# A change to a kernel

A Trainium2 kernel in raw Bass. Each change is traced through the code before it is run; then its result is given, and at the end why.

## The inputs

The reference program's inputs, by name, type and shape:

~~~text
x: float32 [8, 128, 256]
ctx_512: float32 [8, 128, 64]
L0_attn_Wq: float32 [256, 256]
L0_attn_bq: float32 [256]
L0_attn_Wk: float32 [256, 256]
L0_attn_bk: float32 [256]
L0_attn_Wv: float32 [256, 256]
L0_attn_bv: float32 [256]
L0_attn_Wo: float32 [256, 256]
L0_attn_bo: float32 [256]
L0_ffn_gate_w: float32 [8, 256]
L0_ffn_W: float32 [256, 256]
L0_ffn_atoms: float32 [64, 2048]
L0_ffn_expert_atom_weights: float32 [8, 64]
L0_ffn_importance: float32 [8, 2048]
L0_ffn_mask_idx: int32 [2048]
L1_attn_Wq: float32 [256, 256]
L1_attn_Wk: float32 [64, 256]
L1_attn_Wv: float32 [64, 256]
L1_attn_Wo: float32 [256, 256]
L1_xattn_Wq: float32 [256, 256]
L1_xattn_Wkv_expand: float32 [512, 64]
L1_xattn_Wout: float32 [256, 256]
L1_ffn_gate_w: float32 [256, 32]
L1_ffn_w_gate: float32 [32, 256, 176]
L1_ffn_w_up: float32 [32, 256, 176]
L1_ffn_w_down: float32 [32, 176, 256]
L1_ffn_sw_gate: float32 [256, 352]
L1_ffn_sw_up: float32 [256, 352]
L1_ffn_sw_down: float32 [352, 256]
~~~

## The kernel

This version passes the check below. Parts that the changes do not touch are left out, as marked.

~~~python
from contextlib import ExitStack
import numpy as np
import concourse.bass as bass
from concourse import mybir
F32 = mybir.dt.float32
F32R = mybir.dt.float32r
BF16 = mybir.dt.bfloat16
I32 = mybir.dt.int32
U32 = mybir.dt.uint32
ALU = mybir.AluOpType
ACT = mybir.ActivationFunctionType
AX = mybir.AxisListType
B, S, D = 8, 128, 256
KT = D // 128
CTX = 64
EPS = 1e-5
MASKED = -1e30
E0, ATOMS, NS = 8, 64, 2048
E1, TOP, MI = 32, 6, 176
# ... lines 20 to 26 stand in the diff
SHARE = 2
SROWS = 128 // SHARE
# ... lines 29 to 34 left out
        self.name, self.causal, self.scale = name, causal, scale
        self.wide = wide
        self.own_kv, self.project, self.rope, self.bias, self.out = own_kv, project, rope, bias, out
# ... lines 38 to 51 left out
        at = kv * COL if self.wide else kv // 4 * (4 * COL + COL // 2) + kv % 4 * COL - kv // 4 * (COL // 2)
# ... lines 53 to 57 left out
def wait_apart(T, eng, sem, value):
    eng.wait_ge(sem, value)
    eng.sem_inc(T.passed, 1)
class Stage:
    def __init__(self, nc, prefix):
        self.nc, self.prefix, self.sems = nc, prefix, []
    def sem(self, name):
        self.sems.append(self.nc.alloc_semaphore(f"{self.prefix}_{name}"))
        return self.sems[-1]
    def __enter__(self):
        return self
    def __exit__(self, *failed):
        if not failed[0]:
            self.nc.clear_and_free_semaphores(self.sems)
            self.nc.all_engine_barrier()
def attention(nc, cfgs, T, F):
    V = B * len(cfgs)
# ... lines 75 to 78 left out
    before = [sum(n[:v]) for v in range(V + 1)]
# ... lines 80 to 97 left out
    with Stage(nc, "at") as stage, ExitStack() as ctx:
        sem = stage.sem
# ... lines 100 to 132 left out
        rstd_done = sem("rstd_done")
        ln_done = sem("ln_done")
# ... lines 135 to 140 stand in the diff
        base_done = sem("base_done")
        base_used = sem("base_used")
# ... lines 143 to 147 left out
        weight_exp = sem("weight_exp")
        f_var_done = sem("f_var_done")
# ... lines 150 to 155 stand in the diff
            if c == hosted(w) - 1 and has(soon):
                return soon, 0
# ... lines 158 to 166 left out
            return t_pair(w, c - 1)
        def vaug(v):
# ... lines 169 to 175 stand in the diff
                sp.dma_start(F.m_re[:, j, :], F.table[j * 128 * 256:(j + 1) * 128 * 256, :]
                             .rearrange("(p r) e -> p (r e)", p=128)).then_inc(table_back, 16)
        @block.tensor
        def _(pe):
            def transpose_x(m):
                if not (has(m) and own[m].project):
                    return
# ... lines 183 to 188 stand in the diff
                    pe.wait_ge(ln_done, m - B + 1)
                pe.sem_inc(T.passed, 1)
                for j in range(KT):
                    last = pe.transpose(PA[:, j * 128:(j + 1) * 128], T.x_all[:, m % B, j * 128:(j + 1) * 128], T.ident[:])
# ... lines 193 to 195 left out
            def project(m):
# ... lines 197 to 213 left out
                for a in range(2):
# ... lines 215 to 218 left out
                    else:
                        last = pe.matmul(PB[:, a * 128:(a + 1) * 128], T.x1_wkv[0:CTX, a * 128:(a + 1) * 128], T.xT[0:CTX, 256:384],
                                         start=True, stop=True)
                last.then_inc(proj_done, 1)
            def project_v(m):
# ... lines 224 to 229 stand in the diff
                else:
                    last = pe.matmul(PA[:, 0:256], T.xT[0:CTX, 256:384], T.x1_wkv[0:CTX, 256:512], start=True, stop=True)
                last.then_inc(vproj_done, 1)
            def transpose_qk(m):
# ... lines 234 to 247 left out
                pe.transpose(PB[:, 0:128], T.qs[m % 2][:, 4, :], T.ident[:]).then_inc(t2_done, 1)
            def scores(v, c, u, r):
                j = 2 * (c % 2) + u
                rows = slice(32 * j, 32 * j + 32)
                first = r == 0 and not own[v].causal
# ... lines 253 to 317 left out
            def transpose_maxima(m):
# ... lines 319 to 322 left out
                pe.transpose(PB[:, 0:128], T.nm[:, :].bitcast(F32), T.ident[:]).then_inc(nmt_done, 1)
            def values(pair):
# ... lines 325 to 333 left out
                for r in range(2):
                    for x in range(4):
                        if cfg.wide:
                            u, kv, slot, first = x // 2, 8 * r + 4 * c + x, 2 * r + x % 2, c == 0 and r == 0
                            quarter, at = kv % 4, kv // 4
                        else:
                            u, kv, slot, first = r, 4 * (c % 2) + 2 * r + c // 2, x, c == 0 and r == 0
# ... lines 341 to 344 left out
            def transpose_pv(m):
# ... lines 346 to 348 left out
                for j in range(4):
                    last = pe.transpose(PV[:, j * 128:(j + 1) * 128], T.pvs[:, j * 128:(j + 1) * 128], T.ident[:])
                last.then_inc(pvt_done, 1)
            def transpose_att(m):
                if not (has(m) and own[m].out):
                    return
# ... lines 355 to 360 stand in the diff
            def project_out(m):
# ... lines 362 to 364 left out
                for j in range(KT):
# ... lines 366 to 371 stand in the diff
                pe.wait_ge(ln_done, B + t + 1)
                if t > 0:
                    pe.wait_ge(base_used, t)
                for j in range(KT):
                    last = pe.transpose(M[:, j * 128:(j + 1) * 128], T.x_all[:, t, j * 128:(j + 1) * 128], T.ident[:])
                last.then_inc(f_xt_done, 1)
            def ffn_base(t):
                if t == B:
                    return
                if t == 0:
                    pe.wait_ge(T.later_loaded, T.later_count)
# ... lines 383 to 387 left out
            def ffn_pair(t, q):
                p = 4 * t + q
                if p == 0:
                    pe.wait_ge(exp_done, 2 * before[FFN_AT])
# ... lines 392 to 412 left out
            for w, c, count in hosts:
# ... lines 414 to 438 left out
                else:
                    values(previous(w, c))
# ... lines 441 to 446 stand in the diff
                if not (has(m) and own[m].project):
# ... lines 448 to 462 left out
            def copy_v(m, cfgs):
# ... lines 464 to 473 left out
                else:
                    if m % B >= 3:
                        act.wait_ge(pv_done, before[m - 2])
                    v = T.c_all[:, m % B, :]
                act.activation(own[m].values(vaug(m))[..., 0:own[m].d], own[m].kv_heads(v), ACT.Copy).then_inc(v_ready, 1)
            def exponentials(pair):
# ... lines 480 to 485 left out
                for u in range(2):
                    act.wait_ge(st_done, 2 * t + u + 1)
                    act.activation(T.pt[2 * (t % 2) + u][:, :], STB[u][:, :], ACT.Exp, scale=own[v].scale).then_inc(exp_done, 1)
            def copy_pv(m):
                if not has(m):
                    return
                act.wait_ge(pv_done, before[m + 1])
                act.activation(T.pvs[:, :], PV[:, :], ACT.Copy).then_inc(pvs_copied, 1)
# ... lines 494 to 498 left out
            def copy_att(m):
# ... lines 500 to 502 left out
                act.activation(T.atT[:], M[:, 0:256], ACT.Copy).then_inc(at_copied, 1)
            def ffn_xt(t):
# ... lines 505 to 511 left out
                act.activation(F.xT[t % 2][:], M[:, 0:256], ACT.Copy).then_inc(f_xt_copied, 1)
            def ffn(w, c):
# ... lines 514 to 516 left out
                elif t is not None and c % 2 == 0:
                    act.wait_ge(f_step, t * STEPS + 3)
# ... lines 519 to 527 stand in the diff
                    copy_pv(unit(w - 1))
# ... lines 529 to 546 left out
        def _(dve):
            def rope(m):
# ... lines 549 to 552 left out
                src = PA[:, 0:320].rearrange("p (h e) -> p h e", e=d)
                cos = T.rope[:, 0:8].unsqueeze(1).broadcast_to([128, 40, 8])
                half = d // 2
                a = T.rope_a[:, :].rearrange("p (h e) -> p h e", e=d)
                r = T.rope_b[:, :].rearrange("p (h e) -> p h e", e=d)
                dve.tensor_tensor(a, src, cos, ALU.mult).then_inc(rope_a, 1)
                for lo in (0, half):
                    sin = T.rope[:, 8 + lo:8 + lo + half].unsqueeze(1).broadcast_to([128, 40, half])
                    dve.tensor_tensor(r[:, :, lo:lo + half], src[:, :, half - lo:d - lo], sin, ALU.mult).then_inc(rope_a, 1)
# ... lines 562 to 565 left out
                dve.tensor_tensor(out, T.rope_a[:, :].rearrange("p (g j z) -> p g j z", g=5, j=4),
                                  T.rope_b[:, :].rearrange("p (g j z) -> p g j z", g=5, j=4), ALU.add).then_inc(staged, 1)
# ... lines 568 to 609 left out
            def split_maxima(m):
# ... lines 611 to 613 left out
                nm = T.nm[:, :].rearrange("p (j r) -> p j r", j=4)
# ... lines 615 to 670 left out
            def choose(t):
# ... lines 672 to 690 left out
                dve.tensor_scalar(F.rw1[:], T.iota[:, 0:E0], F.topf[:, 1:2], F.p1[:], ALU.is_equal, ALU.mult).then_inc(f_step, 1)
                after(10)
                dve.tensor_tensor(F.rw[:], F.rw[:], F.rw1[:], ALU.add).then_inc(f_step, 1)
            def ffn_start(t):
                dve.tensor_tensor(F.acc[:, 0, :], M[:, 0:256], T.x_all[:, t, :], ALU.add).then_inc(base_used, 1)
                dve.wait_ge(base_used, t + 1)
                dve.wait_ge(f_step, t * STEPS + STEPS)
            def ffn_add(t, e):
                if e % 2 == 0:
                    dve.wait_ge(pair_done, t * 4 + (e // 2 + 1))
                if e:
                    dve.wait_ge(added, t * E0 + e)
                dve.scalar_tensor_tensor(F.acc[:, (e + 1) % 2, :], STB[e // 2 % 2][:, (e % 2) * 256:(e % 2 + 1) * 256],
                                         F.rw[:, e:e + 1], F.acc[:, e % 2, :], ALU.mult, ALU.add).then_inc(added, 1)
            def ffn_stats(t):
                dve.wait_ge(added, t * E0 + E0)
# ... lines 707 to 710 left out
                dve.tensor_scalar(F.vare[:], F.mv[:, 1:2], EPS, None, ALU.add).then_inc(f_var_done, 1)
            def ffn_norm(t):
                dve.wait_ge(f_rstd_done, t + 1)
                dve.tensor_scalar(T.x_all[:, t, :], F.acc[:, 0, :], F.mv[:, 0:1], F.rstd[:], ALU.subtract, ALU.mult).then_inc(f_normed, 1)
                dve.wait_ge(f_normed, t + 1)
            def ffn(w, c):
                t = tile_of(w, c)
                if w == FFN_AT - 1 and c in (1, 2):
                    dve.wait_ge(table_back, 16 * KT)
                    j = c - 1
                    dve.tensor_copy(F.m[:, j, :, :], F.m_re[:, j, :].rearrange("p (r e) -> p e r", e=E0)).then_inc(m_ready, 1)
                elif t is not None and c % 2 == 0:
                    if t == 0:
                        dve.wait_ge(m_ready, 2)
                        dve.wait_ge(T.later_loaded, T.later_count)
# ... lines 726 to 731 left out
                elif t is not None:
                    for e in range(E0 // 2, E0):
                        ffn_add(t, e)
# ... lines 735 to 740 stand in the diff
                    split_maxima(unit(w + 1))
                if c == 0:
                    norm(unit(w - 2))
                    rope(unit(w + 2))
# ... lines 745 to 753 left out
                    value_rows(unit(w + 2))
# ... lines 755 to 760 stand in the diff
        def _(pool):
            def stage_qk(m):
# ... lines 763 to 771 left out
                pool.tensor_copy(T.qs[m % 2][:, 4, :].rearrange("p (j z) -> p j z", z=32)[:, :, 0:16],
                                 T.c_all[:, m % B, :].rearrange("p (j z) -> p j z", z=16)).then_inc(staged, 1)
            def rstd(m):
# ... lines 775 to 779 left out
                pool.tensor_tensor(T.rstd[:], T.vare[:], T.half[:], ALU.pow).then_inc(rstd_done, 1)
            def place_entries(t):
                if not 0 <= t < NS // 128:
# ... lines 783 to 790 stand in the diff
            pool.wait_ge(v_cleared, 6)
            wide_cfg, narrow_cfg = ATTN0, CROSS0
            for i in range(3):
                pool.memset(wide_cfg.values(T.vaug_wide[i])[..., wide_cfg.d:wide_cfg.d + 1], 1.0).then_inc(v_ones, 1)
                pool.memset(narrow_cfg.values(T.vaug[i])[..., narrow_cfg.d:narrow_cfg.d + 1], 1.0).then_inc(v_ones, 1)
# ... lines 796 to 807 stand in the diff
                if t is not None and c % 2 == 1:
                    pool.wait_ge(f_var_done, t + 1)
                    pool.tensor_tensor(F.rstd[:], F.vare[:], T.half[:], ALU.pow).then_inc(f_rstd_done, 1)
class Memory:
    def __init__(self, nc, start, end):
        self.nc, self.at, self.end = nc, start, end
    def __call__(self, name, shape, dt=F32):
        size = int(np.prod(shape[1:])) * (2 if dt == BF16 else 4)
        size = (size + 31) // 32 * 32
        assert self.at + size <= self.end, f"{name} does not fit: {self.at + size} > {self.end}"
        t = self.nc.alloc_sbuf_tensor_at(name, list(shape), dt, offset=self.at)
        self.at += size
        return t
class Tensors:
    pass
def flat(x_all, t):
    return x_all[:, bass.ds(t, 1), :].rearrange("p a c -> p (a c)")
def ktiles(w):
# ... lines 826 to 962 stand in the diff
        xt_done = sem("xt_done")
# ... lines 964 to 984 left out
        block = ctx.enter_context(nc.Block())
        tr, gu, share, logits, table = banks[0:2], banks[2:4], banks[4:6], banks[6], banks[7]
        @block.gpsimd
        def _(pool):
            def add_share(t):
                if t == 0:
                    pool.wait_ge(x_stored, 16)
                pool.wait_ge(share_ready, t + 1)
                pool.tensor_tensor(T.x_all[:, t, :], T.x_all[:, t, :], G.share[t % 2][:], ALU.add).then_inc(shared, 1)
            pool.memset(T.wd[64:128, 0:UNITS - LOW, :, :].rearrange("p u j n -> p (u j n)"), 0.0).then_inc(T.high_cleared, 1)
            pool.wait_ge(T.high_cleared, 1)
            for v in range(2 * B):
                pool.wait_ge(sil_ready, v + 1)
                pool.tensor_tensor(G.h[v % 2][:], G.sil[v % 2][:], G.up[v % 2][:], ALU.mult).then_inc(h_ready, 1)
                if v % 2 == 1 and v > 1:
                    add_share(v // 2 - 1)
            add_share(B - 1)
        @block.sync
        def _(sp):
            sp.dma_start(G.x_rows.rearrange("(t p) c -> p t c", p=128), T.x_all[:]).then_inc(x_stored, 16)
            sp.wait_ge(T.high_cleared, 1)
            T.high_count = load_units(a, T, range(LOW, UNITS), sp, T.high_loaded)
            sp.wait_ge(x_stored, 16)
        @block.tensor
        def _(pe):
# ... lines 1010 to 1078 left out
        def _(act):
# ... lines 1080 to 1106 left out
        def _(dve):
# ... lines 1108 to 1124 left out
            lower = T.lower[:].rearrange("p (g h) -> p g h", g=GROUPS).unsqueeze(1).broadcast_to([128, B, GROUPS, GROUPS])
# ... lines 1126 to 1152 left out
            src = 0
            for shift in (1, 2, 4, 8, 16):
                then(dve.tensor_tensor(G.upto[1 - src][:, 16:48], G.upto[src][:, 16:48], G.upto[src][:, 16 - shift:48 - shift], ALU.add))
                src = 1 - src
# ... lines 1157 to 1198 left out
def load_units(a, T, units, eng, sem):
    lo, hi = max(units.start - 2, 0), units.stop - 2
    at, end = lo + 2, hi + 2
# ... lines 1202 to 1215 left out
def experts(nc, a, T, G, banks):
    with Stage(nc, "e") as stage, ExitStack() as ctx:
        sem = stage.sem
# ... lines 1219 to 1231 left out
        block = ctx.enter_context(nc.Block())
# ... lines 1233 to 1241 left out
        def _(pool):
            def step(c):
                n = c + 5
                if has(n):
                    if n >= 4:
                        pool.wait_ge(xt_done, n - 3)
                    pool.indirect_dma_start(G.xg[n % 4][:], None, G.x_rows[:, :],
                                            bass.IndirectOffsetOnAxis(ap=G.x_row[:, n:n + 1], axis=0)).then_inc(gathered[n % 4], 16)
                n = c - 1
                if has(n):
                    pool.wait_ge(out_ready, n + 1)
                    pool.indirect_dma_start(G.out_rows[:, :], bass.IndirectOffsetOnAxis(ap=G.out_row[:, n:n + 1], axis=0),
                                            G.og[n % 4][:], None).then_inc(scattered[n % 4], 16)
            in_order(step)
            for par in range(4):
                pool.wait_ge(scattered[par], SLOTS // 4 * 16)
        @block.tensor
        def _(pe):
# ... lines 1260 to 1263 left out
            def step(c):
# ... lines 1265 to 1274 left out
                if has(n):
# ... lines 1276 to 1279 left out
                    for j in range(KT):
                        lower = T.wgu[:, bass.ds(unit[n], 1), j, :].rearrange("p a n -> p (a n)")
# ... lines 1282 to 1294 left out
                if has(n):
# ... lines 1296 to 1299 left out
                    for j in range(2):
                        lower = T.wd[:, bass.ds(unit[n] * -1 + (UNITS - 1), 1), j, :].rearrange("p a n -> p (a n)")
# ... lines 1302 to 1312 left out
        def _(act):
            def step(c):
                n = c + 2
                if has(n):
                    act.wait_ge(xt_done, n + 1)
                    act.activation(G.xgT[n % 2][:], trx[n % 2][:, 0:D], ACT.Copy).then_inc(xt_copied, 1)
                n = c + 1
                if has(n):
                    act.wait_ge(gu_done, n + 1)
                    act.activation(G.sil[n % 2][:], gu[n % 2][:, 0:MI], ACT.Silu).then_inc(sil_ready, 1)
                n = c
                if has(n):
                    act.wait_ge(tr_done, n + 1)
                    act.activation(G.hT[n % 2][0:MH, :], trh[n % 2][0:MH, 0:256], ACT.Copy).then_inc(ht_ready, 1)
                n = c + 3
                if has(n):
                    if n >= 2:
                        act.wait_ge(gu_done, n - 1)
                    unit = act.value_load(G.unit[0:1, SHARE * n + 1:SHARE * n + 2], min_val=0, max_val=UNITS - 1)
                    act.activation(G.wgu[n % 2][:], T.wgu[:, bass.ds(unit, 1), :, :].rearrange("p a k n -> p (a k) n"), ACT.Copy).then_inc(wgu_ready, 1)
            act.wait_ge(T.low_loaded, T.low_count)
            act.wait_ge(T.high_loaded, T.high_count)
            in_order(step)
        @block.vector
        def _(dve):
            def step(c):
                n = c + 1
                if has(n):
                    dve.wait_ge(sil_ready, n + 1)
                    dve.tensor_tensor(G.h[n % 2][:], gu[n % 2][:, MI:2 * MI], G.sil[n % 2][:], ALU.mult).then_inc(h_ready, 1)
                n = c - 1
                if has(n):
                    dve.wait_ge(down_done, n + 1)
                    if n >= 4:
                        dve.wait_ge(scattered[n % 4], landed(n, 1))
                    dve.tensor_copy(G.og[n % 4][:], down_bank[n % 2][:, 0:D]).then_inc(out_ready, 1)
                n = c + 1
                if has(n):
                    if n >= 2:
                        dve.wait_ge(down_done, n - 1)
                    unit = dve.value_load(G.unit[0:1, SHARE * n + 1:SHARE * n + 2], min_val=0, max_val=UNITS - 1)
                    dve.tensor_copy(G.wd[n % 2][:], T.wd[:, bass.ds(unit * -1 + (UNITS - 1), 1), :, :].rearrange("p a k n -> p (a k) n")).then_inc(wd_ready, 1)
            dve.wait_ge(T.low_loaded, T.low_count)
            dve.wait_ge(T.high_loaded, T.high_count)
            in_order(step)
def combine(nc, T, G, out):
    with Stage(nc, "c") as stage, ExitStack() as ctx:
        sem = stage.sem
        loaded = [sem(f"loaded{t}") for t in range(B)]
# ... lines 1362 to 1365 left out
        block = ctx.enter_context(nc.Block())
# ... lines 1367 to 1369 left out
        def _(act):
            for t in range(1, B, 2):
                act.dma_start(G.y[:, t, :, :], entries[t]).then_inc(loaded[t], 16)
        @block.gpsimd
        def _(pool):
            pool.wait_ge(res, sums + B + 1)
            pool.tensor_tensor(G.rstd[:], G.vare[:], T.half[:, 0:1].broadcast_to([128, B]), ALU.pow).then_inc(rstd_done, 1)
        @block.sync
        def _(sp):
            for t in range(0, B, 2):
                sp.dma_start(G.y[:, t, :, :], entries[t]).then_inc(loaded[t], 16)
            for t in range(B):
                sp.wait_ge(res, sums + B + 1 + t + 1)
                sp.dma_start(out[t, :, :], T.x_all[:, t, :]).then_inc(stored, 16)
            sp.wait_ge(stored, 16 * B)
        @block.vector
        def _(dve):
            done = 0
            for pair in range(B // 2):
                for k in range(TOP):
                    for t in (2 * pair, 2 * pair + 1):
                        if k == 0:
                            dve.wait_ge(loaded[t], 16)
                        else:
                            dve.wait_ge(res, done - 1)
                        dve.scalar_tensor_tensor(T.x_all[:, t, :], G.y[:, t, k, :], G.w[:, t, k:k + 1], T.x_all[:, t, :],
                                                 ALU.mult, ALU.add).then_inc(res, 1)
                        done += 1
            for t in range(B):
                dve.wait_ge(res, sums)
                dve.bn_stats(G.stats[:, t, :], T.x_all[:, t, :]).then_inc(stat, 1)
            for t in range(B):
                dve.wait_ge(stat, t + 1)
                dve.bn_aggr(G.mv[:, t, :], G.stats[:, t, :]).then_inc(res, 1)
            dve.wait_ge(res, sums + B)
            dve.tensor_scalar(G.vare[:], G.mv[:, :, 1], EPS, None, ALU.add).then_inc(res, 1)
            dve.wait_ge(rstd_done, 1)
            for t in range(B):
                dve.tensor_scalar(T.x_all[:, t, :], T.x_all[:, t, :], G.mv[:, t, 0:1], G.rstd[:, t:t + 1],
                                  ALU.subtract, ALU.mult).then_inc(res, 1)
def decoder(nc, a, out):
    with ExitStack() as ctx:
        T, F, G = Tensors(), Tensors(), Tensors()
        banks = [ctx.enter_context(nc.psum_tensor(f"bank{i}", [128, 512], F32)) for i in range(8)]
        T.SB, T.STB, T.PV, T.PA, T.PB, T.M = banks[0:2], banks[2:4], banks[4], banks[5], banks[6], banks[7]
        start = (nc.sbuf_base + 31) // 32 * 32
        end = nc.sbuf_usable_end // 32 * 32
        weights = UNITS * (2 * KT * MI + 2 * D) * 4
        keep = Memory(nc, start, end - weights)
        units = Memory(nc, end - weights, end)
        T.wgu = units("wgu", [128, UNITS, KT, 2 * MI])
        middle = units.at
        T.wd = units("wd", [128, UNITS, 2, D])
        T.x_all = keep("x_all", [128, B, D])
        T.ident = keep("ident", [128, 128])
        T.half = keep("half", [128, 1])
        T.iota = keep("iota", [128, E1])
        T.lower = keep("lower", [128, GROUPS * GROUPS])
        T.row, T.columns_bf = keep("row", [128, 2]), keep("columns_bf", [128, 128], BF16)
        T.spare = keep("spare", [128, SLOTS])
        T.before_bf, T.ones_bf = keep("before_bf", [128, 128], BF16), keep("ones_bf", [128, 128], BF16)
        T.f1_gate = keep("f1_gate", [128, KT, E1])
        T.rstd, T.vare = keep("rstd", [128, 1]), keep("vare", [128, 1])
        T.stats, T.mv = keep("stats", [128, 6]), keep("mv", [128, 2])
        kept = keep.at
        BF, first = BF16, keep.at
# ... lines 1436 to 1441 left out
        G.part = keep("g_part", [128, B, TOP, E1])
        keep.at = onehots_end = max(keep.at, onehots.at)
# ... lines 1444 to 1447 left out
        G.before, G.tied = keep("g_before", [128, B, GROUPS, GROUPS]), keep("g_tied", [128, B, GROUPS, GROUPS])
# ... lines 1449 to 1467 left out
        G.wd = [behind_hit("g_wd0", [128, 2, D]), Memory(nc, scores_at, scores_at + 2 * D * 4)("g_wd1", [128, 2, D])]
# ... lines 1469 to 1471 left out
        shared_start = middle - (UNITS - LOW) * KT * 2 * MI * 4
        shared_end = middle + (UNITS - LOW) * 2 * D * 4
        early = Memory(nc, kept, end - weights)
        at = Memory(nc, shared_start, shared_end)
        T.before, T.columns = early("before", [128, 128]), early("columns", [128, 128])
        T.masks, T.kinds, T.rope = early("masks", [128, 256]), early("kinds", [128, 4]), early("rope", [128, 16])
        T.rounds, T.sel = early("rounds", [128, 12]), early("sel", [128, 12, 128], F32R)
        T.c_all = early("c_all", [128, B, CTX])
        T.ident_bf = early("ident_bf", [128, 128], BF16)
        T.mask_qk, T.mask_kq = early("mask_qk", [128, 512], BF16), early("mask_kq", [128, 512], BF16)
        T.b_q, T.b_kk, T.b_k, T.b_v, T.b_o = early("b_q", [128, 2]), early("b_kk", [128, 2]), early("b_k", [128, 2, 2]), early("b_v", [128, 256]), early("b_o", [128, 256])
        T.a0_wqk, T.a0_wv, T.a0_wo = early("a0_wqk", [128, KT, 512]), early("a0_wv", [128, KT, 256]), early("a0_wo", [128, KT, 256])
        T.a1_wqkv, T.a1_wo = early("a1_wqkv", [128, KT, 384]), early("a1_wo", [128, KT, 256])
        T.x1_wq, T.x1_wkv, T.x1_wo = early("x1_wq", [128, KT, 256]), early("x1_wkv", [CTX, 512]), early("x1_wo", [128, KT, 256])
# ... lines 1486 to 1492 stand in the diff
        T.pt = [at(f"pt{i}", [128, 512]) for i in range(4)]
        T.vaug_wide = [at(f"vaug_wide{i}", [128, 16 * COL]) for i in range(3)]
        T.vaug = [at(f"vaug{i}", [128, 2 * (4 * COL + COL // 2)]) for i in range(3)]
# ... lines 1496 to 1502 stand in the diff
        own = Memory(nc, at.at, shared_end)
        F.m_re = at("f_m_re", [128, KT, D * E0])
        T.rope_a, T.rope_b = own("rope_a", [128, 320]), own("rope_b", [128, 320])
        F.xT = [own(f"f_xT{i}", [128, D]) for i in range(2)]
        F.acc = own("f_acc", [128, 2, D])
        F.logit, F.top, F.topi, F.topf = own("f_logit", [128, 8]), own("f_top", [128, 8]), own("f_topi", [128, 8], U32), own("f_topf", [128, 8])
        F.wdiff, F.wexp, F.p0, F.p1 = (own(n, [128, 1]) for n in ("f_wdiff", "f_wexp", "f_p0", "f_p1"))
# ... lines 1510 to 1525 stand in the diff
        combine(nc, T, G, out)
def constants():
    q, k = np.arange(128)[:, None], np.arange(128)[None, :]
    masks = np.concatenate([np.where(k > q, MASKED, 0.0), np.where(q > k, MASKED, 0.0)], 1).astype(np.float32)
    row = np.arange(128)[:, None] % 32
    kinds = np.concatenate([row // 16 == np.arange(2), row // 8 == np.arange(2)], 1).astype(np.float32)
    wide, narrow = np.arange(4), np.arange(8)
    rounds = np.concatenate([(row < 8) & (row % 4 == wide), (row < 16) & (row % 8 == narrow)], 1).astype(np.float32)
# ... lines 1534 to 1536 left out
    rope = np.concatenate([cos, cos, -sin, sin], 1).astype(np.float32)
# ... lines 1538 to 1559 left out
def kernel(**inputs):
# ... lines 1561 to 1563 left out
    arrays = {f"in_{k}": v for k, v in layout(inputs).items()}
# ... lines 1565 to 1568 left out
~~~

## The check

Each version is built for the chip and then run in the instruction-level simulator with its race detector on. The run must end, and the outputs must be finite and agree with the reference within bounds. A version can fail by a data race, a semaphore race, a deadlock, NaN or inf, wrong values, a read of memory that it has not written, or a refusal by the build. The simulator fills memory that was never written with NaN and refuses most reads of bytes that still belong to an earlier tile.

## Change 1, to the kernel above

~~~diff
--- before.py
+++ after.py
@@ -20,7 +20,7 @@
 GROUPS, TOP_GROUPS = 4, 2
 UNITS = E1 + 2
 MH = MI // 2
-EQ = 4
+EQ = 6
 LOW = 18
 ENTRIES = B * TOP
 PART = 6
@@ -135,6 +135,18 @@
         placed = sem("placed")
         rope_a = sem("rope_a")
         table_back = sem("table_back")
+        first_loaded = sem("first_loaded")
+        second_loaded = sem("second_loaded")
+        sparse_loaded = sem("sparse_loaded")
+        cleared = sem("cleared")
+        zeroed = sem("zeroed")
+        v = sem("v")
+        eaw_done = sem("eaw_done")
+        eaw_on_pe = sem("eaw_on_pe")
+        eq_ready = sem("eq_ready")
+        eq_used = sem("eq_used")
+        columns_ready = sem("columns_ready")
+        b_k_ready = sem("b_k_ready")
         m_ready = sem("m_ready")
         f_xt_done = sem("f_xt_done")
         f_xt_copied = sem("f_xt_copied")
@@ -150,6 +162,11 @@
         f_rstd_done = sem("f_rstd_done")
         block = ctx.enter_context(nc.Block())
         PA, PB, M, PV = T.PA, T.PB, T.M, T.PV
+        ST = NS // 128
+        EARLY = {(-2, 1): range(0, 5), (-1, 0): range(5, 10), (-1, 1): range(10, 16)}
+        EARLY_PE = {(-1, 0): range(0, 5), (-1, 1): range(5, 10), (0, 0): range(10, 16)}
+        first, second, sparse = first_loads(T.arrays, T), second_loads(T.arrays, T), sparse_loads(T.arrays, F)
+        sparse_done = 18
         SB, STB = T.SB, T.STB
         def s_pair(w, c):
             nxt, soon = unit(w + 1), unit(w + 2)
@@ -169,7 +186,20 @@
             return (T.vaug_wide if own[v].wide else T.vaug)[v % 3]
         @block.sync
         def _(sp):
+            for dst, src in first:
+                sp.dma_start(dst, src).then_inc(first_loaded, 16)
+            for dst, src in sparse:
+                sp.dma_start(dst, src).then_inc(sparse_loaded, 16)
+            sp.wait_ge(cleared, 1)
+            for j in range(KT):
+                sp.dma_start(F.table[j * 128 * 256:(j + 1) * 128 * 256, :].rearrange("(p r) e -> p (r e)", p=128),
+                             F.m_re[:, j, :]).then_inc(zeroed, 16)
+            later = later_loads(T.arrays, T)
+            for dst, src in later:
+                sp.dma_start(dst, src).then_inc(T.later_loaded, 16)
+            T.later_count = 16 * len(later)
             sp.wait_ge(T.low_cleared, 1)
+            sp.wait_ge(v, sparse_done)
             T.low_count = load_units(T.arrays, T, range(LOW), sp, T.low_loaded)
             sp.wait_ge(placed, NS // 128 * 16)
             for j in range(KT):
@@ -183,6 +213,8 @@
                 if m > 0:
                     pe.wait_ge(q_ready, m)
                     pe.wait_ge(v_ready, m)
+                else:
+                    pe.wait_ge(first_loaded, 16 * len(first))
                 if own[m] is ATTN1:
                     pe.wait_ge(f_normed, m - FFN_AT + 1)
                 elif m >= B:
@@ -224,6 +256,8 @@
                 if not (has(m) and projected_v(own[m])):
                     return
                 pe.wait_ge(q_ready, m + 1)
+                if m == 0:
+                    pe.wait_ge(second_loaded, 16 * len(second))
                 if own[m] is ATTN0:
                     for j in range(KT):
                         last = pe.matmul(PA[:, 0:256], T.xT[:, j * 128:(j + 1) * 128], T.a0_wv[:, j, :], start=(j == 0), stop=(j == KT - 1))
@@ -355,6 +389,8 @@
                 pe.wait_ge(att_ready, m + 1)
                 if m > 0:
                     pe.wait_ge(res_done, m)
+                else:
+                    pe.wait_ge(v, sparse_done)
                 for j in range(KT):
                     last = pe.transpose(M[:, j * 128:(j + 1) * 128], T.att[:, j * 128:(j + 1) * 128], T.ident[:])
                 last.then_inc(at_done, 1)
@@ -366,6 +402,22 @@
                     last = pe.matmul(M[:, 0:256], T.atT[:, j * 128:(j + 1) * 128], T.wo[own[m].name][:, j, :],
                                      start=(j == 0), stop=(j == KT - 1))
                 last.then_inc(out_done, 1)
+            def expert_atoms():
+                pe.wait_ge(v, 3)
+                pe.transpose(PV[0:ATOMS, 128:128 + E0], F.eaw[:], T.ident[0:E0, 0:E0]).then_inc(eaw_on_pe, 1)
+                pe.wait_ge(v, 4)
+                for t in range(ST):
+                    last = pe.matmul(PV[:, t * E0:(t + 1) * E0], F.atoms[:, t * 128:(t + 1) * 128], F.eawT[:],
+                                     start=True, stop=True)
+                last.then_inc(eaw_on_pe, 1)
+            def add_equal(t):
+                if t == 0:
+                    pe.wait_ge(v, 12)
+                pe.wait_ge(eq_ready, t + 1)
+                for u in range(ST):
+                    last = pe.matmul(M[:, u * 24:(u + 1) * 24], F.eq[t % EQ][:, u * 128:(u + 1) * 128],
+                                     F.w3[:, t, :], start=(t == 0 and u == 0), stop=(t == ST - 1), skip_group_check=True)
+                last.then_inc(eq_used, 1)
             def ffn_transpose(t):
                 if t == B:
                     return
@@ -441,6 +493,10 @@
                     transpose_maxima(unit(w + 1))
                     transpose_x(unit(w + 3))
                 ffn(w, c)
+                if (w, c) == (-2, 0):
+                    expert_atoms()
+                for t in EARLY_PE.get((w, c), ()):
+                    add_equal(t)
         @block.scalar
         def _(act):
             def copy_xt(m):
@@ -519,9 +575,15 @@
                     act.activation(F.wexp[:], F.wdiff[:], ACT.Exp).then_inc(weight_exp, 1)
                 elif t is not None:
                     ffn_xt(t + 1)
+            for dst, src in second:
+                act.dma_start(dst, src).then_inc(second_loaded, 16)
             for w, c, count in hosts:
                 exponentials(t_pair(w, c))
                 ffn(w, c)
+                if (w, c) == (-2, 0):
+                    act.wait_ge(v, 1)
+                    act.activation(F.eaw[:], F.eaw[:], ACT.Exp, bias=F.eawmax[:], accum_out=F.eawsum[:]).then_inc(eaw_done, 1)
+                    act.activation(F.imp[:], F.imp[:], ACT.Exp, scale=-1.0).then_inc(eaw_done, 1)
                 if count == 2 and c == 0:
                     copy_q(unit(w + 2), True)
                     copy_q(unit(w + 2), False)
@@ -735,6 +797,64 @@
                     ffn_stats(t)
                 elif w == FFN_AT + FFN_HOSTS and c == 0:
                     ffn_norm(B - 1)
+            def equal_places(t):
+                if t == 0:
+                    dve.wait_ge(columns_ready, 2)
+                if t >= EQ:
+                    dve.wait_ge(eq_used, t - EQ + 1)
+                dve.tensor_scalar(F.eq[t % EQ][:], F.idx16, F.col_f[:, t:t + 1], None, ALU.is_equal).then_inc(eq_ready, 1)
+            def atom_weights():
+                dve.wait_ge(sparse_loaded, 16 * len(sparse))
+                dve.tensor_reduce(F.eawmax[:], F.eaw[:], AX.X, ALU.max, negate=True).then_inc(v, 1)
+                dve.tensor_copy(F.col_f[:], F.idx_col[:]).then_inc(columns_ready, 1)
+                dve.tensor_copy(F.idx16, F.idx_row[:]).then_inc(columns_ready, 1)
+                dve.wait_ge(eaw_done, 1)
+                dve.reciprocal(F.eawsum[:], F.eawsum[:]).then_inc(v, 1)
+                dve.wait_ge(v, 2)
+                dve.tensor_scalar(F.eaw[:], F.eaw[:], F.eawsum[:], None, ALU.mult).then_inc(v, 1)
+                dve.wait_ge(eaw_on_pe, 1)
+                dve.tensor_copy(F.eawT[:], PV[0:ATOMS, 128:128 + E0]).then_inc(v, 1)
+                dve.wait_ge(eaw_done, 2)
+                dve.tensor_scalar(F.imp[:], F.imp[:], 1.0, None, ALU.add).then_inc(v, 1)
+                dve.wait_ge(v, 5)
+                dve.reciprocal(F.imp[:], F.imp[:]).then_inc(v, 1)
+            def entry_values():
+                dve.wait_ge(v, 6)
+                dve.wait_ge(eaw_on_pe, 2)
+                dve.tensor_tensor(F.imp[:], PV[:, 0:ST * E0], F.imp[:], ALU.mult).then_inc(v, 1)
+                imp = F.imp[:].rearrange("p (t e) -> p t e", e=E0)
+                steps = 7
+                for part in range(3):
+                    dve.wait_ge(v, steps)
+                    dve.tensor_copy(F.w3[:, :, part * 8:(part + 1) * 8], imp).then_inc(v, 1)
+                    steps += 1
+                    if part < 2:
+                        dve.wait_ge(v, steps)
+                        dve.tensor_tensor(imp, imp, F.w3[:, :, part * 8:(part + 1) * 8], ALU.subtract).then_inc(v, 1)
+                        steps += 1
+            def entry_sums():
+                dve.tensor_scalar(F.pos_hi[:], F.idx_col[:], D - 1, 8, ALU.bitwise_and, ALU.logical_shift_left).then_inc(v, 1)
+                dve.tensor_scalar(F.pos[:], F.idx_col[:], 8, None, ALU.logical_shift_right).then_inc(v, 1)
+                dve.wait_ge(v, 14)
+                dve.tensor_tensor(F.pos[:], F.pos[:], F.pos_hi[:], ALU.bitwise_or).then_inc(v, 1)
+                dve.wait_ge(eq_used, ST)
+                c = M[:, 0:ST * 24].rearrange("p (t s e) -> p t s e", s=3, e=E0)
+                dve.tensor_copy(F.sum8[:], c[:, :, 2, :]).then_inc(v, 1)
+                for part, n in ((1, 16), (0, 17)):
+                    dve.wait_ge(v, n)
+                    dve.tensor_tensor(F.sum8[:], c[:, :, part, :], F.sum8[:], ALU.add).then_inc(v, 1)
+            dve.memset(T.nm[:].bitcast(F32), 0.0)
+            dve.memset(T.half[:], -0.5)
+            dve.memset(T.ones_bf[:], 1.0)
+            dve.wait_ge(first_loaded, 16 * len(first))
+            dve.tensor_copy(T.ident_bf[:], T.ident[:])
+            dve.tensor_tensor(T.b_k[:], T.b_kk[:].unsqueeze(1).broadcast_to([128, 2, 2]), T.kinds[:, 0:2].unsqueeze(2).broadcast_to([128, 2, 2]), ALU.mult).then_inc(b_k_ready, 1)
+            dve.tensor_copy(T.sel[:], T.rounds[:].unsqueeze(2).broadcast_to([128, 12, 128]))
+            for i, m in enumerate((T.mask_qk, T.mask_kq)):
+                dve.tensor_copy(m[:].rearrange("p (h k) -> p h k", h=4),
+                                T.masks[:, i * 128:(i + 1) * 128].unsqueeze(1).broadcast_to([128, 4, 128]))
+            dve.wait_ge(b_k_ready, 1)
+            dve.wait_ge(second_loaded, 16 * len(second))
             for w, c, count in hosts:
                 maxima(s_pair(w, c))
                 if c == count - 2:
@@ -755,6 +875,14 @@
                 if c == count - 1:
                     residual(unit(w - 1))
                 ffn(w, c)
+                if (w, c) == (-2, 0):
+                    atom_weights()
+                if (w, c) == (-2, 1):
+                    entry_values()
+                for t in EARLY.get((w, c), ()):
+                    equal_places(t)
+                if (w, c) == (0, 1):
+                    entry_sums()
             dve.tensor_copy(T.before_bf[:], T.before[:])
             dve.tensor_copy(T.columns_bf[:], T.columns[:])
         @block.gpsimd
@@ -783,8 +911,12 @@
                     return
                 if t > 0:
                     wait_apart(T, pool, placed, t * 16)
+                else:
+                    pool.wait_ge(v, sparse_done)
+                    pool.wait_ge(zeroed, 16 * KT)
                 pool.indirect_dma_start(F.table[:, :], bass.IndirectOffsetOnAxis(ap=F.pos[:, t:t + 1], axis=0),
                                         F.sum8[:, t, :], None).then_inc(placed, 16)
+            pool.memset(F.m_re[:], 0.0).then_inc(cleared, 1)
             for i in range(3):
                 pool.memset(T.vaug_wide[i][:], 0.0).then_inc(v_cleared, 1)
                 pool.memset(T.vaug[i][:], 0.0).then_inc(v_cleared, 1)
@@ -796,12 +928,14 @@
             for par in range(2):
                 pool.memset(T.qs[par][:], 0.0).then_inc(pads_cleared, 1)
             pool.wait_ge(pads_cleared, 2)
+            pool.memset(T.wd[64:128, UNITS - LOW:, :, :].rearrange("p u j n -> p (u j n)"), 0.0).then_inc(T.low_cleared, 1)
+            pool.wait_ge(T.low_cleared, 1)
             for w, c, count in hosts:
                 if c == 0:
                     stage_qk(unit(w + 3))
-                    place_entries(2 * w)
+                    place_entries(2 * w - 2)
                 if c == 1:
-                    place_entries(2 * w + 1)
+                    place_entries(2 * w - 1)
                 if c == count - 1:
                     rstd(unit(w - 1))
                 t = tile_of(w, c)
@@ -826,137 +960,25 @@
     return w.rearrange("(k p) n -> p k n", p=128)
 def broadcast(v):
     return v.rearrange("(a n) -> a n", a=1).broadcast_to([128, v.shape[0]])
-def load_first(nc, a, T, F, banks):
-    sparse = [(F.idx_row[:], broadcast(a["L0_ffn_mask_idx"])), (F.idx_col[:], a["mask_idx_columns"]),
-              (F.eaw[:], a["L0_ffn_expert_atom_weights"]), (F.atoms[:], a["L0_ffn_atoms"]), (F.imp[:], a["importance"]),
-              (T.ident[:], a["ident"])]
-    loads = [(T.x_all[:], a["x"].rearrange("b p c -> p b c")), (T.c_all[:], a["ctx_512"].rearrange("b p c -> p b c")),
-             (T.masks[:], a["masks"]), (T.kinds[:], a["kinds"]), (T.rounds[:], a["rounds"]),
-             (T.a0_wqk[:, :, 0:256], ktiles(a["L0_attn_Wq"])), (T.a0_wqk[:, :, 256:512], ktiles(a["L0_attn_Wk"])),
-             (T.a0_wv[:], ktiles(a["L0_attn_Wv"])), (T.a0_wo[:], ktiles(a["L0_attn_Wo"])),
-             (T.b_q[:], a["L0_attn_bq"]), (T.b_kk[:], a["L0_attn_bk"]),
-             (T.b_v[:], broadcast(a["L0_attn_bv"])), (T.b_o[:], broadcast(a["L0_attn_bo"])),
-             ]
-    later = [(T.rope[:], a["rope"]), (T.a1_wqkv[:, :, 0:256], ktiles(a["L1_attn_Wq"])), (T.a1_wqkv[:, :, 256:320], ktiles(a["L1_attn_Wk"])),
-             (T.a1_wqkv[:, :, 320:384], ktiles(a["L1_attn_Wv"])), (T.a1_wo[:], ktiles(a["L1_attn_Wo"])),
-             (T.x1_wq[:], ktiles(a["L1_xattn_Wq"])), (T.x1_wkv[:], a["L1_xattn_Wkv_expand"]),
-             (T.x1_wo[:], ktiles(a["L1_xattn_Wout"])), (T.f0_wg[:, :, 0:256], ktiles(a["L0_ffn_W"])),
-             (T.f0_wg[:, :, 256:264], ktiles(a["L0_ffn_gate_w"])), (T.f1_gate[:], ktiles(a["L1_ffn_gate_w"])),
-             (T.row[:], a["row"]), (T.columns[:], broadcast(a["columns"])),
-             (T.spare[:], a["spare"]), (T.before[:], a["before"]), (T.iota[:], broadcast(a["iota"])), (T.lower[:], broadcast(a["lower"]))]
-    ST = NS // 128
-    with Stage(nc, "m") as stage, ExitStack() as ctx:
-        sem = stage.sem
-        loaded = sem("loaded")
-        sparse_loaded = sem("sparse_loaded")
-        cleared = sem("cleared")
-        zeroed = sem("zeroed")
-        v = sem("v")
-        act = sem("act")
-        pe_s = sem("pe")
-        eq_ready = sem("eq_ready")
-        eq_used = sem("eq_used")
-        columns_ready = sem("columns_ready")
-        block = ctx.enter_context(nc.Block())
-        table = F.table
-        bank_t, bank_d, bank_c = banks[0], banks[1], banks[2]
-        @block.sync
-        def _(sp):
-            for dst, src in sparse:
-                sp.dma_start(dst, src).then_inc(sparse_loaded, 16)
-            for dst, src in loads:
-                sp.dma_start(dst, src).then_inc(loaded, 16)
-            sp.wait_ge(cleared, 1)
-            for j in range(KT):
-                sp.dma_start(table[j * 128 * 256:(j + 1) * 128 * 256, :].rearrange("(p r) e -> p (r e)", p=128),
-                             F.m_re[:, j, :]).then_inc(zeroed, 16)
-            for dst, src in later:
-                sp.dma_start(dst, src).then_inc(T.later_loaded, 16)
-            T.later_count = 16 * len(later)
-            sp.wait_ge(zeroed, 16 * KT)
-        @block.scalar
-        def _(eng):
-            eng.wait_ge(v, 1)
-            eng.activation(F.eaw[:], F.eaw[:], ACT.Exp, bias=F.eawmax[:], accum_out=F.eawsum[:]).then_inc(act, 1)
-            eng.activation(F.imp[:], F.imp[:], ACT.Exp, scale=-1.0).then_inc(act, 1)
-        @block.tensor
-        def _(pe):
-            pe.wait_ge(v, 3)
-            pe.transpose(bank_t[0:ATOMS, 0:E0], F.eaw[:], T.ident[0:E0, 0:E0]).then_inc(pe_s, 1)
-            pe.wait_ge(v, 4)
-            for t in range(ST):
-                last = pe.matmul(bank_d[:, t * E0:(t + 1) * E0], F.atoms[:, t * 128:(t + 1) * 128], F.eawT[:],
-                                 start=True, stop=True)
-            last.then_inc(pe_s, 1)
-            pe.wait_ge(v, 12)
-            for t in range(ST):
-                pe.wait_ge(eq_ready, t + 1)
-                for u in range(ST):
-                    last = pe.matmul(bank_c[:, u * 24:(u + 1) * 24], F.eq[t % EQ][:, u * 128:(u + 1) * 128],
-                                     F.w3[:, t, :], start=(t == 0 and u == 0), stop=(t == ST - 1), skip_group_check=True)
-                last.then_inc(eq_used, 1)
-        @block.vector
-        def _(dve):
-            dve.memset(F.m_re[:], 0.0).then_inc(cleared, 1)
-            dve.memset(T.nm[:].bitcast(F32), 0.0)
-            dve.memset(T.half[:], -0.5)
-            dve.memset(T.ones_bf[:], 1.0)
-            dve.wait_ge(sparse_loaded, 16 * len(sparse))
-            dve.tensor_copy(F.col_f[:], F.idx_col[:]).then_inc(columns_ready, 1)
-            def equal_places(t):
-                if t == 0:
-                    dve.wait_ge(columns_ready, 1)
-                if t >= EQ:
-                    dve.wait_ge(eq_used, t - EQ + 1)
-                dve.tensor_scalar(F.eq[t % EQ][:], F.idx_row[:], F.col_f[:, t:t + 1], None, ALU.is_equal).then_inc(eq_ready, 1)
-            dve.tensor_reduce(F.eawmax[:], F.eaw[:], AX.X, ALU.max, negate=True).then_inc(v, 1)
-            dve.wait_ge(act, 1)
-            dve.reciprocal(F.eawsum[:], F.eawsum[:]).then_inc(v, 1)
-            dve.wait_ge(v, 2)
-            dve.tensor_scalar(F.eaw[:], F.eaw[:], F.eawsum[:], None, ALU.mult).then_inc(v, 1)
-            dve.wait_ge(pe_s, 1)
-            dve.tensor_copy(F.eawT[:], bank_t[0:ATOMS, 0:E0]).then_inc(v, 1)
-            dve.wait_ge(act, 2)
-            dve.tensor_scalar(F.imp[:], F.imp[:], 1.0, None, ALU.add).then_inc(v, 1)
-            dve.wait_ge(v, 5)
-            dve.reciprocal(F.imp[:], F.imp[:]).then_inc(v, 1)
-            for t in range(EQ):
-                equal_places(t)
-            dve.wait_ge(v, 6)
-            dve.wait_ge(pe_s, 2)
-            dve.tensor_tensor(F.imp[:], bank_d[:, 0:ST * E0], F.imp[:], ALU.mult).then_inc(v, 1)
-            imp = F.imp[:].rearrange("p (t e) -> p t e", e=E0)
-            steps = 7
-            for part in range(3):
-                dve.wait_ge(v, steps)
-                dve.tensor_copy(F.w3[:, :, part * 8:(part + 1) * 8], imp).then_inc(v, 1)
-                steps += 1
-                if part < 2:
-                    dve.wait_ge(v, steps)
-                    dve.tensor_tensor(imp, imp, F.w3[:, :, part * 8:(part + 1) * 8], ALU.subtract).then_inc(v, 1)
-                    steps += 1
-            for t in range(EQ, ST):
-                equal_places(t)
-            dve.tensor_scalar(F.pos_hi[:], F.idx_col[:], D - 1, 8, ALU.bitwise_and, ALU.logical_shift_left).then_inc(v, 1)
-            dve.tensor_scalar(F.pos[:], F.idx_col[:], 8, None, ALU.logical_shift_right).then_inc(v, 1)
-            dve.wait_ge(v, 14)
-            dve.tensor_tensor(F.pos[:], F.pos[:], F.pos_hi[:], ALU.bitwise_or).then_inc(v, 1)
-            dve.wait_ge(eq_used, ST)
-            c = bank_c[:, 0:ST * 24].rearrange("p (t s e) -> p t s e", s=3, e=E0)
-            dve.tensor_copy(F.sum8[:], c[:, :, 2, :]).then_inc(v, 1)
-            for part, n in ((1, 16), (0, 17)):
-                dve.wait_ge(v, n)
-                dve.tensor_tensor(F.sum8[:], c[:, :, part, :], F.sum8[:], ALU.add).then_inc(v, 1)
-            dve.wait_ge(loaded, 16 * len(loads))
-            dve.tensor_copy(T.ident_bf[:], T.ident[:])
-            dve.tensor_copy(T.sel[:], T.rounds[:].unsqueeze(2).broadcast_to([128, 12, 128]))
-            dve.tensor_tensor(T.b_k[:], T.b_kk[:].unsqueeze(1).broadcast_to([128, 2, 2]), T.kinds[:, 0:2].unsqueeze(2).broadcast_to([128, 2, 2]), ALU.mult)
-            for i, m in enumerate((T.mask_qk, T.mask_kq)):
-                dve.tensor_copy(m[:].rearrange("p (h k) -> p h k", h=4),
-                                T.masks[:, i * 128:(i + 1) * 128].unsqueeze(1).broadcast_to([128, 4, 128]))
-        @block.gpsimd
-        def _(pool):
-            pool.memset(T.wd[64:128, UNITS - LOW:, :, :].rearrange("p u j n -> p (u j n)"), 0.0).then_inc(T.low_cleared, 1)
+def first_loads(a, T):
+    return [(T.ident[:], a["ident"]), (T.x_all[:], a["x"].rearrange("b p c -> p b c")),
+            (T.a0_wqk[:, :, 0:256], ktiles(a["L0_attn_Wq"])), (T.a0_wqk[:, :, 256:512], ktiles(a["L0_attn_Wk"])),
+            (T.b_q[:], a["L0_attn_bq"]), (T.b_kk[:], a["L0_attn_bk"]), (T.kinds[:], a["kinds"]), (T.masks[:], a["masks"]),
+            (T.rounds[:], a["rounds"])]
+def second_loads(a, T):
+    return [(T.a0_wv[:], ktiles(a["L0_attn_Wv"])), (T.b_v[:], broadcast(a["L0_attn_bv"])), (T.a0_wo[:], ktiles(a["L0_attn_Wo"])),
+            (T.b_o[:], broadcast(a["L0_attn_bo"])), (T.c_all[:], a["ctx_512"].rearrange("b p c -> p b c"))]
+def sparse_loads(a, F):
+    return [(F.idx_col[:], a["mask_idx_columns"]), (F.eaw[:], a["L0_ffn_expert_atom_weights"]), (F.imp[:], a["importance"]),
+            (F.atoms[:], a["L0_ffn_atoms"]), (F.idx_row[:], broadcast(a["L0_ffn_mask_idx"]))]
+def later_loads(a, T):
+    return [(T.rope[:], a["rope"]), (T.a1_wqkv[:, :, 0:256], ktiles(a["L1_attn_Wq"])), (T.a1_wqkv[:, :, 256:320], ktiles(a["L1_attn_Wk"])),
+            (T.a1_wqkv[:, :, 320:384], ktiles(a["L1_attn_Wv"])), (T.a1_wo[:], ktiles(a["L1_attn_Wo"])),
+            (T.x1_wq[:], ktiles(a["L1_xattn_Wq"])), (T.x1_wkv[:], a["L1_xattn_Wkv_expand"]),
+            (T.x1_wo[:], ktiles(a["L1_xattn_Wout"])), (T.f0_wg[:, :, 0:256], ktiles(a["L0_ffn_W"])),
+            (T.f0_wg[:, :, 256:264], ktiles(a["L0_ffn_gate_w"])), (T.f1_gate[:], ktiles(a["L1_ffn_gate_w"])),
+            (T.row[:], a["row"]), (T.columns[:], broadcast(a["columns"])),
+            (T.spare[:], a["spare"]), (T.before[:], a["before"]), (T.iota[:], broadcast(a["iota"])), (T.lower[:], broadcast(a["lower"]))]
 def route(nc, a, T, G, banks):
     with Stage(nc, "r") as stage, ExitStack() as ctx:
         sem = stage.sem
@@ -1486,7 +1508,6 @@
         T.wo = {"a0": T.a0_wo, "a1": T.a1_wo, "x1": T.x1_wo}
         T.f0_wg = early("f0_wg", [128, KT, 264])
         T.nm, T.nmf = at("nm", [128, 128], F32R), [at(f"nmf{i}", [128, 4, 8]) for i in range(2)]
-        load_at = at.at
         T.qT, T.kk = ([at(f"{n}{i}", [128, 512]) for i in range(3)] for n in ("qT", "kk"))
         T.nm1 = at("nm1", [128, 128], F32R)
         T.qs = [at(f"qs{i}", [128, 5, 128]) for i in range(2)]
@@ -1496,7 +1517,6 @@
         T.pvs = at("pvs", [128, 512])
         T.xT = at("xT", [128, 384])
         T.att, T.atT, T.rec, T.res, T.xb = at("att", [128, D]), at("atT", [128, D]), at("rec", [128, 32]), at("res", [128, D]), at("xb", [128, D])
-        T.arrays = a
         ST = NS // 128
         F.table = nc.dram_tensor("sparse_table", [D * D, E0], F32).ap()
         F.m = at("f_m", [128, KT, E0, D])
@@ -1510,16 +1530,17 @@
         F.rw, F.rw1 = own("f_rw", [128, 8]), own("f_rw1", [128, 8])
         F.rstd, F.vare = own("f_rstd", [128, 1]), own("f_vare", [128, 1])
         F.stats, F.mv = own("f_stats", [128, 6]), own("f_mv", [128, 2])
-        ff = Memory(nc, load_at, shared_end - 2 * KT * D * E0 * 4)
+        ff = Memory(nc, end - weights, shared_start)
         F.eaw, F.eawmax, F.eawsum = ff("f_eaw", [E0, ATOMS]), ff("f_eawmax", [E0, 1]), ff("f_eawsum", [E0, 1])
         F.atoms, F.eawT, F.imp = ff("f_atoms", [ATOMS, NS]), ff("f_eawT", [ATOMS, E0]), ff("f_imp", [128, ST * E0])
         F.idx_row, F.idx_col = ff("f_idx_row", [128, NS], I32), ff("f_idx_col", [128, ST], I32)
         F.col_f, F.pos_hi, F.w3 = ff("f_col_f", [128, ST]), ff("f_pos_hi", [128, ST], I32), ff("f_w3", [128, ST, 3 * E0], BF16)
+        F.idx16 = ff("f_idx16", [128, NS // 2], U32)[:].bitcast(mybir.dt.uint16)
         F.eq = [ff(f"f_eq{i}", [128, NS], BF16) for i in range(EQ)]
         F.pos, F.sum8 = early("f_pos", [128, ST], I32), early("f_sum8", [128, ST, E0])
+        T.arrays = a
         T.passed, T.later_loaded, T.low_loaded, T.low_cleared, T.high_loaded, T.high_cleared = (
             ctx.enter_context(nc.semaphore(n)) for n in ("passed", "later_loaded", "low_loaded", "low_cleared", "high_loaded", "high_cleared"))
-        load_first(nc, a, T, F, banks)
         attention(nc, (ATTN0, CROSS0, ATTN1, CROSS1), T, F)
         route(nc, a, T, G, banks)
         experts(nc, a, T, G, banks)
~~~

### Trace

1. Hunks in order.
 - `EQ` goes from 4 to 6.
 - Twelve semaphores join the attention stage, with the `EARLY`/`EARLY_PE` schedules and `sparse_done = 18`.
 - SP issues first, sparse, zeroing and later loads, and waits on `v` before the low weights.
 - PE gains waits in `transpose_x`, `project_v` and `transpose_att`, plus `expert_atoms` (bank PV) and `add_equal` (bank M).
 - ACT issues the second loads and runs two Exps at (-2,0).
 - DVE gains the sparse arithmetic and the constant setup.
 - Pool zeroes `F.m_re`, clears the low `wd` rows, and places entries one host later.
 - `load_first` goes, with its stage barrier.
 - `ff` moves to `end - weights .. shared_start`, and `F.idx16` is new.

2. Does `ff` fit? `shared_start` is `middle` minus 16·2816 = 45056. `wgu` is 34·2816 = 95744, so 50688 bytes are free. The names take: eaw, max and sum 320; atoms 8192 (8512); eawT 32 (8544); imp 512 (9056); idx_row 8192 (17248); idx_col, col_f and pos_hi 192 (17440); w3 768 (18208); idx16 4096 (22304); six eq at 4096 (46880). That leaves 3808 bytes. `qT`, `kk` and the other `at` buffers no longer share bytes with it.

3. Who overwrites `ff` next? `load_units(..., range(LOW), ...)` writes the low `wgu` units, after `sp.wait_ge(v, sparse_done)`. Count of `v`: max 1, reciprocal 2, eaw 3, eawT 4, imp+1 5, reciprocal 6, product 7, then w3/subtract 8 to 12, pos_hi 13, pos 14, or 15, sum8 16 to 18. The total is 18. PE's reads of `eq` and `w3` precede `eq_used` 16, which DVE awaits before its 16th increment. ACT's reads precede `eaw_done` 2. The reload therefore follows every use.

4. Are all former loads still made? ident, x, wqk twice, b_q, b_kk, kinds, masks and rounds are nine in `first`; wv, b_v, wo, b_o and c_all are five in `second`; five are sparse. The list is complete, and each wait uses 16 times the list's own length. `T.later_count` is set in the sync body, which is written before its users' bodies. `T.arrays = a` now precedes `attention`.

5. Removing the stage barrier removes the order between loads and readers. PE's first read of `ident`, `x_all` and `wqk` follows `first_loaded` 144. DVE's read of `b_q` follows PE's projection through `proj_done`. `T.a0_wv` follows `second_loaded` in `project_v`. DVE waits on both before its loop. Pool's read of `c_all` comes at w = 5 for unit 8 if cross units begin there; pool waited at w = 1 on `v` ≥ 18, and DVE made that only after `second_loaded`. These chains hold.

6. Constants made by DVE: `b_k` is followed by `dve.wait_ge(b_k_ready, 1)`. `ident_bf`, `sel` and the masks carry no semaphore. Can PE read masks early? The lines that wait ahead of `scores` are left out. VectorE's queue is strict FIFO by the Trainium skill's TensorE page, yet the VectorE page warns that same-engine reads still need a wait, so FIFO issue alone does not prove visibility to PE. Later DVE increments follow these copies, but whether PE awaits one before its first mask matmul is not printed. No fault is shown.

7. PV bank. The transpose writes columns 128:136; DVE copies them after `eaw_on_pe` 1; PE writes columns 0:128 only after `v` ≥ 4; DVE reads after `eaw_on_pe` 2. The next PE user, `values` for unit 0, is later than `add_equal(0)`, which waits `v` ≥ 12, past that read. Each of the 16 matmuls has `start=True`, but every group is single, so clearing bits loses no sum.

8. M bank. Only `t == 0 and u == 0` starts; by the Trainium skill's PSUM page this clears the bits of the whole bank and quadrants, so groups 1 to 15 overwrite first and later add. Does another user enter M before round 15? `transpose_att(0)` waits `v` ≥ 18, after DVE has read the sums. The FFN users are far later. The accumulation stays whole.

9. Ring of six. DVE writes 0..4 at (-2,1), 5..9 at (-1,0), 10..15 at (-1,1). Slot 0 is reused at t = 6 after `eq_used` 1; t = 9 needs 4, and PE makes 5 at (-1,0). At (-1,1), t = 15 needs 10, which PE reaches with rounds 5..9 there. PE at (0,0) needs `eq_ready` 16, given at (-1,1). `entry_sums` at (0,1) needs `eq_used` 16. No cycle appears.

10. The atom chain at (-2,0): PE waits `v` 3, from DVE, which waits `eaw_done` 1, from ACT, which waits `v` 1. Could DVE be stuck before `atom_weights`? ACT issues `copy_q(unit(w + 2), ...)` after its `v` wait, and `project_v` waits `q_ready`. If `value_rows(unit(w + 2))` ran on DVE in that same host slot, and awaited that projection, and if the `q_ready` it needs came from ACT's `copy_q`, a cycle would form. Its guarding condition is left out, so the cycle is not shown.

11. New operands. `idx16` holds 1024 words bitcast to 2048 uint16; places below 65536 fit, and DVE compares them exactly in fp32. The copies wait `sparse_loaded`, and the reader waits `columns_ready` 2. Does `v` as a name clash? Printed functions that bind `v` do so locally, and those that use the semaphore do not bind it.

12. `m_re` and the table. Pool's memset raises `cleared`; SP then writes the table; pool awaits `zeroed` 32 and `v` 18 before entry 0. Entries run at w = 1..8 through `2 * w - 2` and `2 * w - 1`, covering 0..15. SP's refill of `m_re` awaits `placed` 256, after `zeroed`. The shift still covers every entry.

13. Weighing: the printed counts, slots and bank handovers agree. The riskiest new access is the accumulation in M across hosts, closed by `pe.wait_ge(v, sparse_done)` in `transpose_att`. The residual doubts are the unseen position of `value_rows` and the unseen wait ahead of the mask matmul. The forecast is a pass.

Verdict before the run: it passes the check (chance of passing: 73 in 100).

### Result

The version passed the check. It also gave the right result on a Trainium2 chip.

## Why change 1 passed

A near version failed with a data race:

~~~text
RaceCondition: Serialization hazard (Pool instruction with Q7 core 4 writing SBUF partitions 64-79 then Pool instruction with Q7 core 0 writing SBUF partitions 64-79): the earlier instruction is Pool instruction #19 and engine Pool is only synchronized with Pool instructions through #11 when the current instruction issues; two Q7 cores both reading, or both writing, the same 16 SBUF partitions at the same time can corrupt data and hang the Pool engine (seen on trn2 hardware). Make the Pool engine wait for the earlier instruction's completion before it issues the current one.
Earlier instruction:
[cut]
~~~

From that version to this one:

~~~diff
--- before.py
+++ after.py
@@ -928,6 +928,7 @@
             for par in range(2):
                 pool.memset(T.qs[par][:], 0.0).then_inc(pads_cleared, 1)
+            pool.wait_ge(pads_cleared, 2)
             pool.memset(T.wd[64:128, UNITS - LOW:, :, :].rearrange("p u j n -> p (u j n)"), 0.0).then_inc(T.low_cleared, 1)
-            pool.wait_ge(pads_cleared, 2)
+            pool.wait_ge(T.low_cleared, 1)
             for w, c, count in hosts:
                 if c == 0:
~~~

It most easily breaks where Pool clears the low `wd` rows. That memset moved from `load_first`, where it was the only printed Pool instruction in its block, into attention's Pool stream among memsets that start at partition 0.

In a Pool compute instruction the Q7 cores count from the operand's start partition. For `pool.memset(T.qs[par][:], 0.0)` core 4 writes partitions 64-79. For `pool.memset(T.wd[64:128, ...` core 0 writes them. The skill's GPSIMD page says consecutive Pool instructions are no barrier between cores, so core 0 may start while core 4 is still writing.

The near version issued the `wd` memset before `pool.wait_ge(pads_cleared, 2)`. Its message reports core 4 then core 0 writing 64-79. The later instruction is the `wd` memset, the only printed attention Pool write starting at 64 and the one that the repair puts behind a wait; the earlier is likely a `qs` memset, as the message names only #19.

Here that wait stands first: its 2 is one increment from each `qs` memset. `pool.wait_ge(T.low_cleared, 1)` then holds the host loop's start-0 work behind the `wd` memset; a version lacking only that wait is not shown. The rule comes from the message; the page supports the missing order.

The trace in hindsight. The pass was reasoned from the semaphore, space and PSUM bank checks of steps 2 to 9, which recount correctly: 46880 of 50688 bytes, 18 increments of `v`, ring needs of 4 and 10. None of these counts is false. The gap is an omission. Step 1 lists the moved `wd` clear, but step 12 follows only `m_re`, the table and the entries, so the Pool neighbours with different start partitions were never compared and the two waits never cited. Step 5 hedges on where the cross units begin. Steps 6 and 10 rested on left-out lines, the wait before the mask matmul and the place of `value_rows`; the pass settles both for the simulator, and the chip run gave the right result.

To carry over. When a Pool memset on partitions 64-127 moves among Pool instructions that start at partition 0, check for a completion wait both before and after it, since the Q7 cores count from each operand's start partition.
